# A change to a kernel

A Trainium2 kernel in raw Bass. Each change is traced through the code before it is run; then its result is given, and at the end why.

## The inputs

From the reference program:

~~~python
kernel_name = 'mk_conv_attn_hybrid_d4_conv_nhwc768_r4_2fae20'
~~~

The reference program's inputs, by name, type and shape:

~~~text
x: float32 [4, 16, 16, 192]
L0_conv_in_proj_w: float32 [192, 192]
L0_conv_conv_w: float32 [96, 1, 3, 3]
L0_conv_conv_b: float32 [96]
L0_conv_x_proj_w: float32 [4, 44, 96]
L0_conv_dt_projs_w: float32 [4, 96, 12]
L0_conv_dt_projs_b: float32 [4, 96]
L0_conv_A_logs: float32 [384, 16]
L0_conv_Ds: float32 [384]
L0_conv_out_norm_g: float32 [96]
L0_conv_out_norm_b: float32 [96]
L0_conv_out_proj_w: float32 [192, 96]
L1_conv_w_qkv: float32 [192, 576]
L1_conv_w_out: float32 [192, 192]
L2_attn_w_qkv: float32 [576, 192]
L2_attn_b_qkv: float32 [576]
L2_attn_w_proj: float32 [192, 192]
L2_attn_b_proj: float32 [192]
L2_attn_w_fc1: float32 [768, 192]
L2_attn_b_fc1: float32 [768]
L2_attn_w_fc2: float32 [192, 768]
L2_attn_b_fc2: float32 [192]
L2_attn_g1: float32 [192]
L2_attn_beta1: float32 [192]
L2_attn_g2: float32 [192]
L2_attn_beta2: float32 [192]
L2_attn_scales: float32 [13]
L2_ffn_gate_w: float32 [16, 192]
L2_ffn_w1: float32 [16, 512, 192]
L2_ffn_w2: float32 [16, 192, 512]
L2_ffn_w3: float32 [16, 512, 192]
L2_ffn_sw1: float32 [1024, 192]
L2_ffn_sw2: float32 [192, 1024]
L2_ffn_sw3: float32 [1024, 192]
L3_attn_w_qkv: float32 [192, 576]
L3_attn_b_qkv: float32 [576]
L3_attn_w_out: float32 [192, 192]
L3_attn_b_out: float32 [192]
L3_ffn_Wr: float32 [8, 192]
L3_ffn_Wi: float32 [8, 768, 192]
L3_ffn_bi: float32 [8, 768]
L3_ffn_Wo: float32 [8, 192, 768]
L3_ffn_bo: float32 [8, 192]
~~~

## The kernel

This version passes the check below. Parts that the changes do not touch are left out, as marked.

~~~python
import concourse.bass as bass
from concourse import mybir
from contextlib import ExitStack
F32 = mybir.dt.float32
BF16 = mybir.dt.bfloat16
F16 = mybir.dt.float16
I16 = mybir.dt.int16
I32 = mybir.dt.int32
U32 = mybir.dt.uint32
ALU = mybir.AluOpType
ACT = mybir.ActivationFunctionType
AX = mybir.AxisListType
ds = bass.ds
NB = 4
HW = 16
L = HW * HW
T = NB * L
C = 192
P = 128
CH = C // 2
NT = T // P
BANK = 512
NHALF = T // BANK
MAGIC = 12582912.0
# ... lines 25 to 29 left out
    def ps(self, name, shape, dt=F32):
# ... lines 31 to 47 left out
    def loop(self, i, steps):
        self.start, self.base, self.k, self.steps = self.k, self.k + i * steps, 0, steps
    def end(self, times):
        assert self.k == self.steps, (self.k, self.steps)
        self.base, self.k = 0, self.start + times * self.steps
# ... lines 53 to 57 left out
        self.var, self.std, self.scale, self.out = s("gn_var"), s("gn_std"), s("gn_scale"), s("gn_out")
        sb = lambda n, sh: (buffers or ctx).sb(f"{pre}_{n}", sh)
        self.st = sb("gn_st", [CH, self.N, 6])
        self.mv = sb("gn_mv", [CH, self.N, 2])
# ... lines 62 to 65 left out
        self.rs = sb("gn_rs", [CH, self.N])
    def vector(self, v, src, dst, ps, ready, order=range(2 * NB)):
# ... lines 68 to 92 left out
    def tensor(self, pe, group, ps, ready=None):
# ... lines 94 to 108 left out
        self.mv = ctx.sb("ln_mv", [P, NT, 2])
        self.sd = ctx.sb("ln_sd", [P, NT])
        self.rs = ctx.sb("ln_rs", [P, NT])
    def vector(self, v, use, src, dst, eps, ready=None):
# ... lines 113 to 134 left out
DI = C // 2
NS = 16
RK = C // 16
CG = P // NS
NG = DI // CG
# ... lines 140 to 149 left out
def scan_layer(nc, const, X, D):
    with ExitStack() as stack:
# ... lines 152 to 171 left out
        ps = ctx.ps("ps_l1", [P, 8, BANK])
        d_dram = nc.dram_tensor("scan_d", (KD, DI, T), F32, kind="Internal").ap()
        S = lambda n: ctx.sem(f"l1_{n}")
# ... lines 175 to 181 left out
        constants, diagonal, summed, folded, folded_sb = S("constants"), S("diagonal"), S("summed"), S("folded"), S("folded_sb")
# ... lines 183 to 187 left out
        started, dA_done, du_bc, dBu_done, scanned, weighted, y_added, y_out, weighted_last = (
            S("started"), S("dA_done"), S("du_bc"), S("dBu_done"), S("scanned"), S("weighted"), S("y_added"), S("y_out"),
            S("weighted_last"))
        shifted, x_added = S("shifted"), S("x_added")
        turned, stats, var, std, rstd, normed, back, gate, res_ps, res = (
            S("turned"), S("stats"), S("var"), S("std"), S("rstd"), S("normed"), S("back"), S("gate"), S("res_ps"), S("res"))
        STEPS = 2 * NG
# ... lines 195 to 203 left out
        group = inner.sb("group", [CH, CH])
# ... lines 205 to 209 left out
        before = inner.sb("before_f", [P, P])
# ... lines 211 to 251 left out
                v.tensor_copy(const["identh"][:, :], const["ident"][:, :]).then_inc(constants, 1)
# ... lines 253 to 269 left out
                v.tensor_copy(const["before"][:, :], before[:, :]).then_inc(constants, 1)
# ... lines 271 to 326 left out
        ex_all = ctx.sb("ex", [P, 2, T])
        ex = ex_all[0:DI]
# ... lines 329 to 335 left out
        mv = ctx.sb("l1_mv", [P, NT, 2])
        st = ctx.sb("l1_st", [P, NT, 6])
        sd = ctx.sb("l1_sd", [P, NT])
        rs = ctx.sb("l1_rs", [P, NT])
# ... lines 340 to 349 left out
        with nc.Block() as block:
# ... lines 351 to 459 left out
            def _(act):
                def take(i, j):
                    act.wait_ge(bc_ps, 2 * i + j + 1)
                    act.activation((Bb, Cb)[j][:, ORDER[i], :], banks(4 + 2 * j, 6 + 2 * j), ACT.Copy).then_inc(bc_sb, 1)
# ... lines 464 to 485 left out
                def integer(w, i):
# ... lines 487 to 494 left out
                    act.activation(qw[q_weights[w][1]][:, :] if i == 3 else src, src, ACT.Identity if i in (0, 3) else ACT.Relu,
                                   scale=qw["rc"][0:parts, unit:unit + 1] if i == 0 else (1.0 if i == 1 else -1.0),
                                   bias=qw["steps"][0:parts, i:i + 1]).then_inc(qw["quantised"], 1)
# ... lines 498 to 603 left out
NH = 12
HE = 16
HG = 4
HK = 7
QT = L // P
KN = 11 * HW
PAIR = 6 * HE
NG3 = NH // HG
VPAD = 3 * 32
def neighbour_layer(nc, K, X, D):
    with ExitStack() as stack:
# ... lines 615 to 617 left out
        group = ctx.sb("n_group", [CH, CH])
# ... lines 619 to 627 left out
        V = ctx.sb("n_V", [P, VPAD + NT * NH * P])
        nm = ctx.sb("n_nm", [P, 2, QT, NH])
        nmT = ctx.sb("n_nmT", [P, 2, L], F16)
        PT = ctx.sb("n_PT", [P, 3, 2, KN])
# ... lines 632 to 635 left out
        ps = ctx.ps("ps_l2", [P, 8, BANK])
        S = lambda n: ctx.sem(f"l2_{n}")
# ... lines 638 to 640 left out
        scores, peak, nm_turned, nm_sb, scored, expd, summed = (
            S("scores"), S("peak"), S("nm_turned"), S("nm_sb"), S("scored"), S("expd"), S("summed"))
        o_sb, bc, inverse, normed, o_proj, added = S("o_sb"), S("bc"), S("inverse"), S("normed"), S("o_proj"), S("added")
        QS = HE ** -0.5
        ORDER = (0, 2, 1, 3)
        UNITS = 3 * NH // 2
        HEADS = NB * NH
        GROUPS = NB * NG3
        LAST = HEADS + 6
        values = lambda t0, t1: V[:, VPAD + t0 * NH * P:VPAD + t1 * NH * P].rearrange("p (x c) -> p x c", c=P)
        qspan = lambda b, k: slice(b * L + k * (L - KN), b * L + k * (L - KN) + KN)
        with nc.Block() as block:
# ... lines 653 to 665 left out
            def _(v):
# ... lines 667 to 673 left out
                def take(u):
                    half, j = divmod(u, UNITS)
                    at = slice(half * BANK, (half + 1) * BANK)
                    dst = Kp[0:PAIR, j // 3, at] if j % 3 == 0 else Q[0:PAIR, 2 * (j // 3) + j % 3 - 1, at]
                    v.wait_ge(picked, u + 1)
                    v.tensor_copy(dst, ps[0:PAIR, 4 + u % 4, :]).then_inc(picked_vec, 1)
                def top(n):
                    b, h = divmod(n, NH)
                    v.wait_ge(scores, n + 1)
                    v.tensor_reduce(nm[:, b % 2, :, h], ps[:, n % 2, 0:QT * KN].rearrange("p (q k) -> p q k", q=QT), AX.X, ALU.max,
                                    negate=True).then_inc(peak, 1)
# ... lines 685 to 728 left out
            def _(act):
# ... lines 730 to 733 left out
                def take_high(i):
                    half, o = i // 4, ORDER[i % 4]
                    act.wait_ge(proj, i + 1)
                    act.activation(hi[:, o, half * BANK:(half + 1) * BANK], ps[0:CH, i if i < 4 else 2 + i % 2, :], ACT.Copy,
                                   scale=QS if o < 2 else 1.0).then_inc(high, 1)
                def take(u):
                    half, j = divmod(u, UNITS)
                    at = slice(half * BANK, (half + 1) * BANK)
                    dst = Kp[0:PAIR, j // 3, at] if j % 3 == 0 else Q[0:PAIR, 2 * (j // 3) + j % 3 - 1, at]
                    act.wait_ge(picked, u + 1)
                    act.activation(dst, ps[0:PAIR, 4 + u % 4, :], ACT.Copy).then_inc(picked_act, 1)
# ... lines 745 to 776 left out
            def _(pe):
# ... lines 778 to 785 left out
                def project(i):
                    half, o = i // 4, ORDER[i % 4]
                    if i >= 6:
                        pe.wait_ge(split, i - 1)
                    elif i >= 4:
                        pe.wait_ge(v_sb, i - 1)
                    for c in range(2):
                        mm = pe.matmul(ps[0:CH, i if i < 4 else 2 + i % 2, :], wqk[:, c, o * CH:(o + 1) * CH],
                                       xn[:, c, half * BANK:(half + 1) * BANK], start=(c == 0), stop=(c == 1))
                    mm.then_inc(proj, 1)
# ... lines 796 to 808 left out
                def score(n):
                    b, h = divmod(n, NH)
                    if h % 2 == 0 and b % 2 == 0:
                        u = UNITS * (b // 2) + 3 * (h // 2) + 2
                        pe.wait_ge(picked_act, u // 2 + 1)
                        pe.wait_ge(picked_vec, (u + 1) // 2)
                    if n < 2:
                        pe.wait_ge(v_sb, n + 1)
                        pe.wait_ge(masked, 32)
                    else:
                        pe.wait_ge(peak, n - 1)
                    for q in range(QT):
                        mm = pe.matmul(ps[:, n % 2, q * KN:(q + 1) * KN], Q[:, h, b * L + q * P:b * L + (q + 1) * P],
                                       Kp[:, h // 2, qspan(b, q)], start=True, stop=True)
                    mm.then_inc(scores, 1)
# ... lines 824 to 831 left out
                def score_turned(n):
# ... lines 833 to 837 left out
                    else:
                        pe.wait_ge(expd, n - 1)
# ... lines 840 to 845 left out
                def output(n):
# ... lines 847 to 849 left out
                    if s == 0:
                        if n4 >= 2:
                            pe.wait_ge(o_sb, n4 - 1)
# ... lines 853 to 855 left out
                    pe.wait_ge(expd, n + 1)
# ... lines 857 to 860 left out
                    mm.then_inc(summed, 1)
                def spread_sums(n):
                    pe.wait_ge(o_sb, n + 1)
                    pe.wait_ge(inverse, n)
                    pe.matmul(ps[:, 7, 0:L], spread[:, :], OTr[:, n % 2, :], start=True, stop=True).then_inc(bc, 1)
                def project_out(b):
                    pe.wait_ge(normed, NG3 * (b + 1))
                    pe.wait_ge(added, b)
                    pe.wait_ge(nm_sb, min(b + 2, NB))
# ... lines 870 to 911 left out
EXP_N = 30
CENTRE = 1536.0
(S_N1, S_WQKV, S_QKV, S_ATTN, S_WPROJ, S_SV, S_R1, S_N2, S_WFC1, S_ACT, S_WFC2, S_M2, S_R2) = range(13)
(K_QKV, K_ATTN, K_X0, K_BI, K_CI, K_INV, K_QB, K_CLAMP, K_XC, K_PROJ, K_FC1, K_FC2, K_T0, K_T1, K_CENTRE, K_FLOOR, K_SQUARE) = range(17)
def quantised_layer(nc, K, X, D, ln):
    with ExitStack() as stack:
        ctx = Ctx(nc, stack)
        sc, rc, wqk, wv, wp, w1, w2 = (K["q"][n] for n in ("sc", "rc", "wqk", "wv", "wp", "w1", "w2"))
        U = ctx.sb("q_U", [P, NT, C])
# ... lines 921 to 924 left out
        kf = ctx.sb("q_kf", [P, 17])
        cols = ctx.sb("q_cols", [CH, 2, 2])
        rows = ctx.sb("q_rows", [P, 5, C])
        bqk = ctx.sb("q_bqk", [P, 6])
        b1 = ctx.sb("q_b1", [P, FT])
        XI = ctx.sb("q_XI", [P, P], F16)
        st = ctx.sb("q_st", [P, NT, 6])
        mv = ctx.sb("q_mv", [P, NT, 2])
        sd = ctx.sb("q_sd", [P, NT])
        rs = ctx.sb("q_rs", [P, 2, NT])
        qh = ctx.sb("q_qh", [P, 4, BANK], F16)
        qk = ctx.sb("q_qk", [P, 6 * T], BF16)
        qkb = ctx.sb("q_qkb", [P, 6, L], BF16)
        vh = ctx.sb("q_vh", [P, 2, 2 * C], F16)
        vi = ctx.sb("q_vi", [P, NT * C], BF16)
        lt = ctx.sb("q_lt", [P, 2, QT, L], F16)
        nm = ctx.sb("q_nm", [P, 2, QT])
        xi = ctx.sb("q_xi", [P, 2, QT, L], F16)
        qi = ctx.sb("q_qi", [P, 2, QT * L], F16)
        e2 = ctx.sb("q_e2", [P, 2, QT, L], I16)
        ex = ctx.sb("q_ex", [P, NH, QT, L])
        sums = ctx.sb("q_sums", [P, NH, QT])
        f0 = ctx.sb("q_f0", [P, NH * QT])
        f1 = ctx.sb("q_f1", [P, NH * QT])
        fac = ctx.sb("q_fac", [P, NH, QT])
        pi = ctx.sb("q_pi", [P, 2, QT, L], F16)
        PT = ctx.sb("q_PT", [P, 2, QT, L], BF16)
# ... lines 952 to 954 left out
        hf = ctx.sb("q_hf", [P, 4, BANK])
        hi = ctx.sb("q_hi", [P, FT, T], BF16)
        ps = ctx.ps("ps_l3", [P, 8, BANK])
        S = lambda n: ctx.sem(f"l3_{n}")
        loaded, vec, constants, scaled, stats, var, std, normed, turned_n, centred, n_ready, n_part = (
            S("loaded"), S("vec"), S("constants"), S("scaled"), S("stats"), S("var"), S("std"), S("normed"), S("turned_n"),
# ... lines 961 to 979 stand in the diff
        with nc.Block() as block:
            @block.sync
            def _(sync):
                for dst, src in ((cols, "q_cols"), (rows, "q_rows"), (bqk, "q_bqk"), (b1, "q_b1")):
                    sync.dma_start(dst[:], D[src].partition_broadcast(P) if src == "q_rows" else D[src]).then_inc(loaded, 16)
            @block.gpsimd
# ... lines 986 to 1010 stand in the diff
                def floor_of(col):
                    c = kf[:, col:col + 1]
                    step(v.tensor_scalar(kf[:, K_T0:K_T0 + 1], c, MAGIC, -MAGIC, ALU.add, ALU.add))
                    step(v.tensor_tensor(kf[:, K_T1:K_T1 + 1], kf[:, K_T0:K_T0 + 1], c, ALU.is_gt))
                    step(v.tensor_tensor(c, kf[:, K_T0:K_T0 + 1], kf[:, K_T1:K_T1 + 1], ALU.subtract))
                k = lambda i: kf[:, i:i + 1]
                s = lambda i: sc[:, i:i + 1]
                r = lambda i: rc[:, i:i + 1]
                for t in range(NT):
                    v.bn_stats(st[:, t, :], X[:, t, :]).then_inc(stats, 1)
                for t in range(NT):
                    v.wait_ge(stats, t + 1)
                    v.bn_aggr(mv[:, t, :], st[:, t, :]).then_inc(stats, 1)
                v.wait_ge(stats, 2 * NT)
                v.tensor_scalar(sd[:, :], mv[:, :, 1], 1e-5, None, ALU.add).then_inc(var, 1)
                v.wait_ge(loaded, 64)
                step(v.tensor_scalar(cols[:, :, 0], cols[:, :, 0], rc[0:CH, S_N1:S_N1 + 1], None, ALU.mult))
                v.tensor_scalar(cols[:, :, 1], cols[:, :, 1], rc[0:CH, S_N1:S_N1 + 1], CENTRE, ALU.mult, ALU.add).then_inc(scaled, 1)
# ... lines 1029 to 1036 left out
                for t in range(NT):
                    v.tensor_scalar(N[:, t, :], X[:, t, :], mv[:, t, 0:1], rs[:, 1, t:t + 1], ALU.subtract, ALU.mult).then_inc(normed, 1)
# ... lines 1039 to 1044 left out
                v.tensor_scalar(bqk[:], bqk[:], r(S_QKV), CENTRE, ALU.mult, ALU.add).then_inc(scaled, 1)
                def integers(dst, part, src, steps, at, signal):
                    v.tensor_scalar(part, src, -CENTRE, 127.0, ALU.add, ALU.min).then_inc(steps, 1)
# ... lines 1048 to 1063 left out
                step(v.tensor_scalar(k(K_QB), k(K_INV), -0.5, CENTRE - 0.5, ALU.mult, ALU.add))
                step(v.tensor_scalar(k(K_CLAMP), k(K_X0), float(EXP_N), None, ALU.mult))
                step(v.tensor_scalar(k(K_XC), k(K_X0), -1024.0, None, ALU.max))
                step(v.tensor_scalar(k(K_SQUARE), k(K_XC), CENTRE, k(K_BI), ALU.mult, ALU.add))
                v.tensor_scalar(XI[:, :], K["ident"][:, :], k(K_XC), -1.0, ALU.mult, ALU.mult).then_inc(constants, 1)
                def operand(n):
                    half, o = order[n]
                    v.wait_ge(evac, n + 1)
                    at = o * T + half * BANK
                    integers(qk[:, at:at + BANK], qh[:, n % 4, :], qh[:, n % 4, :], q_part, n + 1, qk_ready)
                def values(n):
                    v.wait_ge(v_proj, n + 1)
                    if n >= 2:
                        v.wait_ge(v_ready, n - 1)
                    v.scalar_tensor_tensor(vh[:, n % 2, :].rearrange("p (t c) -> p t c", t=2), ps[:, LATE[n], 0:2 * C].rearrange("p (t c) -> p t c", t=2),
                                           k(K_QKV), rows[:, 2, :].unsqueeze(1).broadcast_to([P, 2, C]), ALU.mult, ALU.add).then_inc(v_steps, 1)
                    v.wait_ge(v_steps, 2 * n + 1)
# ... lines 1081 to 1139 stand in the diff
                def row(i):
                    return rows[:, i, :].unsqueeze(1).broadcast_to([P, NT, C])
                def requantised(src, unit, add_to, out_unit):
                    step(v.tensor_scalar(src, src, 127.0, -128.0, ALU.min, ALU.max))
                    step(v.tensor_scalar(src, src, MAGIC, -MAGIC, ALU.add, ALU.add))
                    step(v.scalar_tensor_tensor(src, src, s(unit), add_to, ALU.mult, ALU.add))
                    step(v.tensor_scalar(src, src, r(out_unit), 127.0, ALU.mult, ALU.min))
                    step(v.tensor_scalar(src, src, -128.0, MAGIC, ALU.max, ALU.add))
                    step(v.tensor_scalar(add_to, src, -MAGIC, s(out_unit), ALU.add, ALU.mult))
                for n in range(NT // 2):
                    v.wait_ge(o_proj, n + 1)
                    step(v.scalar_tensor_tensor(pj[:, 2 * n * C:2 * (n + 1) * C].rearrange("p (t c) -> p t c", c=C),
                                                ps[:, n, 0:2 * C].rearrange("p (t c) -> p t c", c=C), k(K_PROJ),
                                                rows[:, 3, :].unsqueeze(1).broadcast_to([P, 2, C]), ALU.mult, ALU.add))
                requantised(pj[:, :], S_SV, flat(U), S_R1)
                ln.vector(v, 0, U, N, 1e-6)
# ... lines 1156 to 1159 left out
                for m in range(FT):
                    for half in range(NHALF):
                        src = hf[:, 2 * (m % 2) + half, :]
                        v.wait_ge(gelu, NHALF * m + half + 1)
                        v.tensor_scalar(src, src, r(S_ACT), 127.0, ALU.mult, ALU.min).then_inc(h_steps, 1)
                    for half in range(NHALF):
                        src = hf[:, 2 * (m % 2) + half, :]
                        v.wait_ge(h_steps, 4 * m + half + 1)
                        v.tensor_scalar(src, src, -128.0, MAGIC, ALU.max, ALU.add).then_inc(h_steps, 1)
                    for half in range(NHALF):
                        src = hf[:, 2 * (m % 2) + half, :]
                        v.wait_ge(h_steps, 4 * m + half + 3)
                        v.tensor_scalar(hi[:, m, half * BANK:(half + 1) * BANK], src, -MAGIC, None, ALU.add).then_inc(hq, 1)
                v.wait_ge(hq, FT * NHALF)
                pj3 = pj[:, :].rearrange("p (t c) -> p t c", c=C)
                for half in range(NHALF):
                    for t in range(4 * half, 4 * half + 4):
                        v.wait_ge(down, t + 1)
                        v.scalar_tensor_tensor(pj3[:, t, :], ps[:, 4 + t % 4, 0:C], k(K_FC2), rows[:, 4, :], ALU.mult, ALU.add).then_inc(down_read, 1)
# ... lines 1179 to 1183 left out
            def _(act):
# ... lines 1185 to 1188 left out
                for n in range(2 * NHALF):
                    half, c = divmod(n, 2)
                    act.wait_ge(turned_n, n + 1)
                    act.activation(nh[:, c, half * BANK:(half + 1) * BANK], ps[0:CH, 4 + n, :], ACT.Identity, scale=cols[:, c, 0:1],
                                   bias=cols[:, c, 1:2]).then_inc(centred, 1)
                def evacuate(n):
                    half, o = order[n]
                    act.wait_ge(proj, n + 1)
                    if n >= 4:
                        act.wait_ge(qk_ready, n - 3)
                    act.activation(qh[:, n % 4, :], ps[:, home(n), :], ACT.Identity, scale=kf[:, K_QKV:K_QKV + 1],
                                   bias=bqk[:, o:o + 1]).then_inc(evac, 1)
# ... lines 1201 to 1247 stand in the diff
                ln.scalar(act, 0)
                for c in range(2):
                    act.wait_ge(turned2, c + 1)
                    act.activation(nT[:, c, :], ps[0:CH, 6 + c, :].bitcast(BF16), ACT.Copy).then_inc(n_sb2, 1)
                for n in range(FT * NHALF):
                    act.wait_ge(up, n + 1)
                    act.wait_ge(hq, max(n - 3, 0))
                    act.activation(hf[:, n % 4, :], ps[:, n % 4, :], ACT.Gelu, scale=kf[:, K_FC1:K_FC1 + 1],
                                   bias=b1[:, n // 2:n // 2 + 1]).then_inc(gelu, 1)
            @block.tensor
            def _(pe):
                for half in range(NHALF):
                    for t in range(4 * half, 4 * half + 4):
                        pe.wait_ge(normed, t + 1)
                        for c in range(2):
                            mm = pe.transpose(ps[0:CH, 4 + 2 * half + c, (t % 4) * P:(t % 4 + 1) * P], N[:, t, c * CH:(c + 1) * CH],
                                              K["ident"][:, :])
                            if t % 4 == 3:
                                mm.then_inc(turned_n, 1)
                pe.wait_ge(K["q"]["quantised"], 20)
                def project(n):
                    half, o = order[n]
                    if n < 6:
                        pe.wait_ge(n_ready, 2)
                        if n >= 4:
                            pe.wait_ge(evac, n - 3)
                    else:
                        pe.wait_ge(n_ready, 4)
                        if n >= 10:
                            pe.wait_ge(evac, n - 3)
                    for c in range(2):
                        mm = pe.matmul(ps[:, home(n), :], wqk[:, (c * 6 + o) * P:(c * 6 + o + 1) * P],
                                       nT[:, c, half * BANK:(half + 1) * BANK], start=(c == 0), stop=(c == 1))
                    mm.then_inc(proj, 1)
                def project_values(n):
                    pe.wait_ge(evac, 12)
                    for t in (2 * n, 2 * n + 1):
                        for c in range(2):
                            mm = pe.matmul(ps[:, LATE[n], (t % 2) * C:(t % 2 + 1) * C], nT[:, c, t * P:(t + 1) * P],
                                           wv[:, c * C:(c + 1) * C], start=(c == 0), stop=(c == 1))
                    mm.then_inc(v_proj, 1)
# ... lines 1289 to 1341 stand in the diff
                    for t in range(4):
                        mm = pe.transpose(ps[0:CH, 4 + n, t * P:(t + 1) * P], Os[:, 4 * half + t, c * CH:(c + 1) * CH], K["ident"][:, :])
                    mm.then_inc(o_turned, 1)
                pe.wait_ge(oT_sb, 2 * NHALF)
                for t in range(NT):
                    for c in range(2):
                        mm = pe.matmul(ps[:, t // 2, (t % 2) * C:(t % 2 + 1) * C], OT[:, c, t * P:(t + 1) * P], wp[:, c * C:(c + 1) * C],
# ... lines 1349 to 1375 left out
class Turned:
    def __init__(self, ctx):
        self.turned, self.copied = ctx.sem("uT_turned"), ctx.sem("uT_copied")
    def tensor(self, pe, use, ln, ln_use, U, ps, ident):
        for n in range(4):
# ... lines 1381 to 1384 left out
            mm.then_inc(self.turned, 1)
    def scalar(self, act, use, uT, ps):
        for n in range(4):
            act.wait_ge(self.turned, 4 * use + n + 1)
            act.activation(uT[:, n % 2, (n // 2) * BANK:(n // 2 + 1) * BANK], ps[0:CH, n, :], ACT.Copy).then_inc(self.copied, 1)
# ... lines 1390 to 1394 left out
WS = 256.0
BS = 2 * P
XW = 3 * P
PARTS_X = 3
OVER = (2 * T - 2) // BS
SLOTS = (16 + OVER) * BS
# ... lines 1401 to 1403 left out
def expert_layer(nc, K, X, D, ln, pre, use, routed, tiles, gated, out=None):
# ... lines 1405 to 1423 left out
    STEPS = len(plan)
# ... lines 1425 to 1432 left out
    with ExitStack() as stack:
        ctx = Ctx(nc, stack)
        U = ctx.sb(f"{pre}_U", [P, NT, C])
# ... lines 1436 to 1442 left out
        first = ctx.sb(f"{pre}_first", [P, routed])
# ... lines 1444 to 1450 left out
        both = ctx.sb(f"{pre}_both", [P, NT, routed], BF16)
        comb = ctx.sb(f"{pre}_comb", [P, NT, routed])
        more = ctx.sb(f"{pre}_more", [P, routed])
# ... lines 1454 to 1472 left out
        bias = ctx.sb(f"{pre}_bias", [P, 4, tiles])
# ... lines 1474 to 1479 left out
        o_sb = ctx.sb(f"{pre}_o", [P, 2, 2, C])
# ... lines 1481 to 1483 left out
        ps = ctx.ps(f"ps_{pre}", [P, 8, BANK])
        half_bank = lambda n: ps[:, n, 0:PARTS_X * P].bitcast(F16)
        S = lambda n: ctx.sem(f"{pre}_{n}")
# ... lines 1487 to 1496 left out
        turned, turned_sb, up, activated, h_full, h_high, h_done, down, taken, added = (
# ... lines 1498 to 1504 left out
        with nc.Block() as block:
            @block.sync
            def _(sync):
                def load(w):
# ... lines 1509 to 1513 left out
                    if late is None:
                        rows = lambda n: slice(expert * n, (expert + 1) * n)
                    else:
# ... lines 1517 to 1519 left out
                        rows = lambda n: ds(pick_up * n, n)
                    sync.dma_start(st_a[a][:, :], D[f"{pre}_ua"][rows(CA), :]).then_inc(w_in[a], 16)
                    for half in range(2):
                        sync.dma_start(st_b[a][half * CB:(half + 1) * CB, :], D[f"{pre}_ub"][rows(CB), :]).then_inc(w_in[a], 16)
# ... lines 1524 to 1752 left out
            def _(act):
# ... lines 1754 to 1791 left out
                def take(b):
                    n = plan[b].arg
                    act.wait_ge(down, b + 1)
                    if n >= 2:
                        act.wait_ge(stored[n % 2], 16 * (n // 2))
                    act.activation(o_sb[:, n % 2, :, :], ps[:, 6 + b % 2, :].rearrange("p (i c) -> p i c", i=2)[:, :, 0:C], ACT.Copy,
                                   scale=1 / WS).then_inc(taken, 1)
# ... lines 1799 to 1846 left out
                def turn(b):
                    n = plan[b].arg
                    pe.wait_ge(x_in[n % 3], 16 * (n // 3 + 1))
                    if n >= 2:
                        pe.wait_ge(turned_sb, n - 1)
                    for part in range(PARTS_X):
                        for i in range(2):
                            mm = pe.transpose(half_bank(4 + n % 2)[:, part * BS + i * P:part * BS + (i + 1) * P],
                                              xg[n % 3][:, i, part * P:(part + 1) * P], K["identh"][:, :])
                    mm.then_inc(turned, 1)
# ... lines 1857 to 1940 left out
def attention_layer(nc, K, X, D, ln, tr, use):
    with ExitStack() as stack:
        ctx = Ctx(nc, stack)
        U = ctx.sb("a_U", [P, NT, C])
# ... lines 1945 to 1949 left out
        rows = ctx.sb("a_rows", [P, 2, C])
        qk = ctx.sb("a_qk", [CH, 4, T])
        vt = ctx.sb("a_v", [P, NT, C])
        nm = ctx.sb("a_nm", [P, NT])
        sums = ctx.sb("a_sums", [P, NT])
        rs = ctx.sb("a_rs", [P, NT])
        Pr = ctx.sb("a_P", [P, 2, QT, L])
        Pn = ctx.sb("a_Pn", [P, 2, QT, L])
        PT = ctx.sb("a_PT", [P, 2, QT, L])
        OT = ctx.sb("a_OT", [CH, 2, 2, L])
        ps = ctx.ps("ps_l5", [P, 8, BANK])
        S = lambda n: ctx.sem(f"l5_{n}")
        loaded, biased, proj, evac, vals, v_sb = S("loaded"), S("biased"), S("proj"), S("evac"), S("vals"), S("v_sb")
        scores, peak, expd, norm, normed, turned, turned_sb, out_ps, out_sb, res_ps, res = (
            S("scores"), S("peak"), S("expd"), S("norm"), S("normed"), S("turned"), S("turned_sb"), S("out_ps"), S("out_sb"),
            S("res_ps"), S("res"))
# ... lines 1966 to 2102 left out
        X = ctx.sb("X", [P, NT, C])
        K = {"ident": ctx.sb("ident", [P, P]), "identb": ctx.sb("identb", [P, P], BF16), "identh": ctx.sb("identh", [P, P], F16),
             "before": ctx.sb("before", [P, P], BF16), "all": ctx.sb("all", [P, P], BF16),
             "scratch_x": nc.dram_tensor("scratch_x", (SLOTS, XW), F16, kind="Internal").ap(),
             "scratch_y": nc.dram_tensor("scratch_y", (SLOTS, C), F32, kind="Internal").ap(),
             "q": {"sc": ctx.sb("q_sc", [P, 13]), "rc": ctx.sb("q_rc", [P, 13]), "steps": ctx.sb("q_steps", [P, 4]),
                   "wqk": ctx.sb("q_wqk", [CH, 2 * 6 * P], BF16), "wv": ctx.sb("q_wv", [CH, 2 * C], BF16),
# ... lines 2110 to 2155 left out
    row = np.arange(PAIR)
    head, part, e = row // (3 * HE), row // HE % 3, row % HE
    picks = []
    for at in range(3):
# ... lines 2160 to 2162 left out
    for at in range(3):
# ... lines 2164 to 2223 left out
    o["first"] = con(np.tile(BS * np.arange(16, dtype=np.float32), (P, 1)))
# ... lines 2225 to 2243 left out
~~~

## The check

Each version is built for the chip and then run in the instruction-level simulator with its race detector on. The run must end, and the outputs must be finite and agree with the reference within bounds. A version can fail by a data race, a semaphore race, a deadlock, NaN or inf, wrong values, a read of memory that it has not written, or a refusal by the build. The simulator fills memory that was never written with NaN and refuses most reads of bytes that still belong to an earlier tile.

## Change 1, to the kernel above

~~~diff
--- before.py
+++ after.py
@@ -961,19 +961,22 @@
             S("centred"), S("n_ready"), S("n_part"))
         proj, evac, q_part, qk_ready, v_proj, v_steps, v_ready = (
             S("proj"), S("evac"), S("q_part"), S("qk_ready"), S("v_proj"), S("v_steps"), S("v_ready"))
-        taken, pool_past = S("taken"), S("pool_past")
+        taken = S("taken")
         scores, shifted, clipped, negmax, diff, quot, rest, expo, square, expd, factor = (
             S("scores"), S("shifted"), S("clipped"), S("negmax"), S("diff"), S("quot"), S("rest"),
             S("expo"), S("square"), S("expd"), S("factor"))
         prob, turned, turned_sb, summed, o_sb = S("prob"), S("turned"), S("turned_sb"), S("summed"), S("o_sb")
         o_turned, oT_sb, o_proj = S("o_turned"), S("oT_sb"), S("o_proj")
         normed2, turned2, n_sb2 = S("normed2"), S("turned2"), S("n_sb2")
-        act_past, h_steps = S("act_past"), S("h_steps")
+        h_steps = S("h_steps")
         up, gelu, hq, down, down_read = S("up"), S("gelu"), S("hq"), S("down"), S("down_read")
         identb = K["identb"]
         flat = lambda a: a[:, :, :].rearrange("p a b -> p (a b)")
         Os_flat = flat(Os)
-        SLOTS = NH + 2
+        HEADS = NB * NH
+        GROUP = NH // 2
+        LAG = 10
+        STEPS = HEADS + LAG + 2
         LATE = (2, 3, 4, 7)
         order = [(half, o) for half in range(NHALF) for o in range(6)]
         home = lambda n: n % 4 if n < 6 else LATE[n % 4]
@@ -986,25 +989,19 @@
             def _(pool):
                 def take(b, group):
                     for o in (group, 3 + group):
-                        pool.sem_inc(pool_past, 1)
-                        pool.tensor_copy(qkb[:, o, :], qk[:, ds(b * L + o * T, L)]).then_inc(taken, 1)
-                def powers(b, more):
-                    for h in range(NH):
-                        pool.wait_ge(quot, b * NH + h + 1)
-                        pool.wait_ge(expd, (b * NH + max(h - 1, 0)) * QT)
-                        pool.sem_inc(pool_past, 1)
-                        pool.tensor_scalar(e2[:, h % 2, :, :].rearrange("p q k -> p (q k)"), qi[:, h % 2, :], -128.0,
-                                           (127 + EXP_N + CENTRE) * 128.0, ALU.mult, ALU.add).then_inc(expo, 1)
-                        if more and h % HG == HG - 1:
-                            pool.wait_ge(scores, b * NH + h + 1)
-                            take(b + 1, h // HG)
+                        pool.tensor_copy(qkb[:, o, :], qk[:, b * L + o * T:b * L + o * T + L]).then_inc(taken, 1)
                 pool.wait_ge(qk_ready, 6)
                 for group in range(3):
                     take(0, group)
-                powers(0, True)
-                with pool.Fori(1, NB - 1) as b:
-                    powers(b, True)
-                powers(NB - 1, False)
+                for h in range(HEADS):
+                    pool.wait_ge(quot, h + 1)
+                    if h >= 2:
+                        pool.wait_ge(expd, (h - 1) * QT)
+                    pool.tensor_scalar(e2[:, h % 2, :, :].rearrange("p q k -> p (q k)"), qi[:, h % 2, :], -128.0,
+                                       (127 + EXP_N + CENTRE) * 128.0, ALU.mult, ALU.add).then_inc(expo, 1)
+                    if h % HG == HG - 1 and h < HEADS - NH:
+                        pool.wait_ge(scores, h + 1)
+                        take(h // NH + 1, h % NH // HG)
             @block.vector
             def _(v):
                 step = Chain(v, vec)
@@ -1081,59 +1078,65 @@
                     integers(vi[:, 2 * n * C:2 * (n + 1) * C], vh[:, n % 2, :], vh[:, n % 2, :], v_steps, 2 * n + 2, v_ready)
                 for n in range(6):
                     operand(n)
-                def slots(b, first, second):
-                    pb = b - 1
-                    for n in range(SLOTS):
-                        h, g, e = n, n - 1, n - 2
-                        if first and h < NH:
-                            v.wait_ge(shifted, b * NH + h + 1)
-                            v.tensor_scalar(lt[:, h % 2, :, :], lt[:, h % 2, :, :], CENTRE + 127.0, CENTRE - 128.0, ALU.min,
-                                            ALU.max).then_inc(clipped, 1)
-                            v.wait_ge(clipped, b * NH + h + 1)
-                            v.tensor_reduce(nm[:, h % 2, :], lt[:, h % 2, :, :], AX.X, ALU.max, negate=True).then_inc(negmax, 1)
-                            v.wait_ge(negmax, b * NH + h + 1)
-                            v.wait_ge(rest, b * NH + max(h - 1, 0))
-                            for q in range(QT):
-                                v.tensor_scalar(xi[:, h % 2, q, :], lt[:, h % 2, q, :], nm[:, h % 2, q:q + 1], k(K_CLAMP), ALU.add,
-                                                ALU.max).then_inc(diff, 1)
-                        if second and 0 <= g < NH:
-                            v.wait_ge(turned, pb * NH + g + 1)
-                            v.wait_ge(summed, pb * NH + max(g - 1, 0))
-                            v.tensor_scalar(PT[:, g % 2, :, :], ps[:, 2 + g % 2, 0:L].bitcast(F16).rearrange("p (k q) -> p k q", k=QT),
-                                            -CENTRE, None, ALU.add).then_inc(turned_sb, 1)
-                        if first and n >= 2:
-                            v.wait_ge(square, b * NH + e + 1)
-                            v.wait_ge(expo, b * NH + e + 1)
-                            if second:
-                                v.wait_ge(prob, (pb * NH + e + 1) * QT)
-                            for q in range(QT):
-                                v.scalar_tensor_tensor(ex[:, e, q, :], ps[:, 5 + e % 2, q * L:(q + 1) * L], k(K_CI), e2[:, e % 2, q, :].bitcast(BF16),
-                                                       ALU.add, ALU.mult, accum_out=sums[:, e, q:q + 1]).then_inc(expd, 1)
-                        if first and not second and 1 <= n < 7:
-                            operand(5 + n)
-                        if first and not second and 7 <= n < 11:
-                            values(n - 7)
-                    if first:
-                        v.wait_ge(expd, (b + 1) * NH * QT)
-                        sf = sums[:, :, :].rearrange("p h q -> p (h q)")
-                        step(v.reciprocal(f0[:, :], sf))
-                        step(v.tensor_scalar(f0[:, :], f0[:, :], 2.0 ** 32, None, ALU.mult))
-                        step(v.tensor_scalar(f1[:, :], f0[:, :], MAGIC, -MAGIC, ALU.add, ALU.add))
-                        step(v.tensor_tensor(f0[:, :], f1[:, :], f0[:, :], ALU.is_gt))
-                        step(v.tensor_tensor(f1[:, :], f1[:, :], f0[:, :], ALU.subtract))
-                        v.tensor_scalar(fac[:, :, :].rearrange("p h q -> p (h q)"), f1[:, :], 2.0 ** -25, None, ALU.mult).then_inc(factor, 1)
+                def start(h):
+                    v.wait_ge(shifted, h + 1)
+                    v.tensor_scalar(lt[:, h % 2, :, :], lt[:, h % 2, :, :], CENTRE + 127.0, CENTRE - 128.0, ALU.min,
+                                    ALU.max).then_inc(clipped, 1)
+                    v.wait_ge(clipped, h + 1)
+                    v.tensor_reduce(nm[:, h % 2, :], lt[:, h % 2, :, :], AX.X, ALU.max, negate=True).then_inc(negmax, 1)
+                    v.wait_ge(negmax, h + 1)
+                    if h >= 2:
+                        v.wait_ge(rest, h - 1)
+                    for q in range(QT):
+                        v.tensor_scalar(xi[:, h % 2, q, :], lt[:, h % 2, q, :], nm[:, h % 2, q:q + 1], k(K_CLAMP), ALU.add,
+                                        ALU.max).then_inc(diff, 1)
+                def take_turned(g):
+                    v.wait_ge(turned, g + 1)
+                    if g >= 2:
+                        v.wait_ge(summed, g - 1)
+                    v.tensor_scalar(PT[:, g % 2, :, :], ps[:, 2 + g % 2, 0:L].bitcast(F16).rearrange("p (k q) -> p k q", k=QT),
+                                    -CENTRE, None, ALU.add).then_inc(turned_sb, 1)
+                def exponential(e):
+                    v.wait_ge(square, e + 1)
+                    v.wait_ge(expo, e + 1)
+                    if e >= NH:
+                        v.wait_ge(prob, (e - NH + 1) * QT)
+                    for q in range(QT):
+                        v.scalar_tensor_tensor(ex[:, e % NH, q, :], ps[:, 5 + e % 2, q * L:(q + 1) * L], k(K_CI), e2[:, e % 2, q, :].bitcast(BF16),
+                                               ALU.add, ALU.mult, accum_out=sums[:, e % NH, q:q + 1]).then_inc(expd, 1)
+                def factors(j):
+                    v.wait_ge(expd, (j + 1) * GROUP * QT)
+                    if j >= 2:
+                        v.wait_ge(prob, (j - 1) * GROUP * QT)
+                    at = slice((j % 2) * GROUP * QT, (j % 2 + 1) * GROUP * QT)
+                    sf = sums[:, :, :].rearrange("p h q -> p (h q)")[:, at]
+                    step(v.reciprocal(f0[:, at], sf))
+                    step(v.tensor_scalar(f0[:, at], f0[:, at], 2.0 ** 32, None, ALU.mult))
+                    step(v.tensor_scalar(f1[:, at], f0[:, at], MAGIC, -MAGIC, ALU.add, ALU.add))
+                    step(v.tensor_tensor(f0[:, at], f1[:, at], f0[:, at], ALU.is_gt))
+                    step(v.tensor_tensor(f1[:, at], f1[:, at], f0[:, at], ALU.subtract))
+                    v.tensor_scalar(fac[:, :, :].rearrange("p h q -> p (h q)")[:, at], f1[:, at], 2.0 ** -25, None, ALU.mult).then_inc(factor, 1)
                 step(v.tensor_scalar(rows[:, 2, :], rows[:, 2, :], r(S_QKV), CENTRE, ALU.mult, ALU.add))
-                slots(0, True, False)
-                for row, unit in ((0, S_N2), (1, S_N2), (3, S_SV), (4, S_M2)):
-                    step(v.tensor_scalar(rows[:, row, :], rows[:, row, :], r(unit), None, ALU.mult))
-                for t in range(NT):
-                    step(v.tensor_scalar(U[:, t, :], X[:, t, :], mv[:, t, 0:1], rs[:, 0, t:t + 1], ALU.subtract, ALU.mult))
-                with v.Fori(1, NB) as b:
-                    step.loop(b - 1, 5)
-                    slots(b, True, True)
-                step.end(NB - 1)
-                slots(NB, False, True)
-                v.wait_ge(factor, NB)
+                for n in range(STEPS):
+                    if n < HEADS:
+                        start(n)
+                    if 0 <= n - LAG - 1 < HEADS:
+                        take_turned(n - LAG - 1)
+                    if 0 <= n - 2 < HEADS:
+                        exponential(n - 2)
+                        if (n - 2) % GROUP == GROUP - 1:
+                            factors((n - 2) // GROUP)
+                    if 1 <= n < 7:
+                        operand(5 + n)
+                    if 7 <= n < 11:
+                        values(n - 7)
+                    if 12 <= n < 12 + NT:
+                        t = n - 12
+                        step(v.tensor_scalar(U[:, t, :], X[:, t, :], mv[:, t, 0:1], rs[:, 0, t:t + 1], ALU.subtract, ALU.mult))
+                    if n == 24:
+                        for row, unit in ((0, S_N2), (1, S_N2), (3, S_SV), (4, S_M2)):
+                            step(v.tensor_scalar(rows[:, row, :], rows[:, row, :], r(unit), None, ALU.mult))
+                v.wait_ge(factor, 2 * NB)
                 def clip_round(dst, src, signal):
                     step(v.tensor_scalar(src, src, 127.0, -128.0, ALU.min, ALU.max))
                     return v.tensor_scalar(dst, src, MAGIC, -MAGIC, ALU.add, ALU.add).then_inc(signal, 1)
@@ -1201,47 +1204,50 @@
                 act.wait_ge(scaled, 2)
                 for n in range(6):
                     evacuate(n)
-                def shift(b, h):
-                    act.wait_ge(scores, b * NH + h + 1)
-                    act.wait_ge(diff, (b * NH + max(h - 1, 0)) * QT)
+                def shift(h):
+                    act.wait_ge(scores, h + 1)
+                    if h >= 2:
+                        act.wait_ge(diff, (h - 1) * QT)
                     act.activation(lt[:, h % 2, :, :].rearrange("p q k -> p (q k)"), ps[:, h % 2, :], ACT.Identity,
                                    scale=kf[:, K_ATTN:K_ATTN + 1], bias=kf[:, K_CENTRE:K_CENTRE + 1]).then_inc(shifted, 1)
-                def slots(b, first, second):
-                    pb = b - 1
-                    if second:
-                        act.wait_ge(factor, pb + 1)
-                    if first:
-                        shift(b, 0)
-                    for n in range(SLOTS):
-                        h, g = n, n - 1
-                        if first and h + 1 < NH:
-                            shift(b, h + 1)
-                        if second and h < NH:
-                            act.wait_ge(turned, pb * NH + max(h - 1, 0))
-                            for q in range(QT):
-                                act.activation(pi[:, h % 2, q, :], ex[:, h, q, :], ACT.Identity, scale=fac[:, h, q:q + 1],
-                                               bias=kf[:, K_FLOOR:K_FLOOR + 1]).then_inc(prob, 1)
-                        if first and 0 <= g < NH:
-                            act.wait_ge(rest, b * NH + g + 1)
-                            act.activation(ps[:, 5 + g % 2, :], ps[:, 5 + g % 2, :], ACT.Square,
-                                           bias=kf[:, K_SQUARE:K_SQUARE + 1]).then_inc(square, 1)
-                        if first and h < NH:
-                            act.wait_ge(diff, (b * NH + h + 1) * QT)
-                            act.wait_ge(rest, b * NH + max(h - 1, 0))
-                            act.wait_ge(expo, b * NH + max(h - 1, 0))
-                            act.activation(qi[:, h % 2, :], xi[:, h % 2, :, :].rearrange("p q k -> p (q k)"), ACT.Identity,
-                                           scale=kf[:, K_INV:K_INV + 1], bias=kf[:, K_QB:K_QB + 1]).then_inc(quot, 1)
-                        if first and not second and n < 6:
-                            evacuate(6 + n)
-                    if second:
-                        act.wait_ge(summed, (pb + 1) * NH)
-                        act.sem_inc(act_past, 1)
-                        act.activation(Os_flat[:, ds(pb * QT * C, QT * C)], ps[:, 4, 0:QT * C], ACT.Copy).then_inc(o_sb, 1)
+                def weigh(p):
+                    if p % GROUP == 0:
+                        act.wait_ge(factor, p // GROUP + 1)
+                    if p >= 2:
+                        act.wait_ge(turned, p - 1)
+                    for q in range(QT):
+                        act.activation(pi[:, p % 2, q, :], ex[:, p % NH, q, :], ACT.Identity, scale=fac[:, p % NH, q:q + 1],
+                                       bias=kf[:, K_FLOOR:K_FLOOR + 1]).then_inc(prob, 1)
+                def squares(g):
+                    act.wait_ge(rest, g + 1)
+                    act.activation(ps[:, 5 + g % 2, :], ps[:, 5 + g % 2, :], ACT.Square,
+                                   bias=kf[:, K_SQUARE:K_SQUARE + 1]).then_inc(square, 1)
+                def quotient(h):
+                    act.wait_ge(diff, (h + 1) * QT)
+                    if h >= 2:
+                        act.wait_ge(rest, h - 1)
+                        act.wait_ge(expo, h - 1)
+                    act.activation(qi[:, h % 2, :], xi[:, h % 2, :, :].rearrange("p q k -> p (q k)"), ACT.Identity,
+                                   scale=kf[:, K_INV:K_INV + 1], bias=kf[:, K_QB:K_QB + 1]).then_inc(quot, 1)
+                def take_sums(b):
+                    act.wait_ge(summed, (b + 1) * NH)
+                    act.activation(Os_flat[:, b * QT * C:(b + 1) * QT * C], ps[:, 4, 0:QT * C], ACT.Copy).then_inc(o_sb, 1)
                 act.wait_ge(constants, 1)
-                slots(0, True, False)
-                with act.Fori(1, NB) as b:
-                    slots(b, True, True)
-                slots(NB, False, True)
+                shift(0)
+                for n in range(STEPS):
+                    if n + 1 < HEADS:
+                        shift(n + 1)
+                    if n > LAG + NH and (n - LAG - 2) % NH == 0:
+                        take_sums((n - LAG - 2) // NH - 1)
+                    if 0 <= n - LAG < HEADS:
+                        weigh(n - LAG)
+                    if 0 <= n - 1 < HEADS:
+                        squares(n - 1)
+                    if n < HEADS:
+                        quotient(n)
+                    if n < 6:
+                        evacuate(6 + n)
+                take_sums(NB - 1)
                 for n in range(2 * NHALF):
                     act.wait_ge(o_turned, n + 1)
                     act.activation(OT[:, n % 2, (n // 2) * BANK:(n // 2 + 1) * BANK], ps[0:CH, 4 + n, :], ACT.Copy).then_inc(oT_sb, 1)
@@ -1289,53 +1295,63 @@
                 for n in range(6):
                     project(n)
                 pe.wait_ge(constants, 1)
-                def slots(b, first, second):
-                    pb = b - 1
-                    for n in range(SLOTS + 1):
-                        h, r, g, e = n, n - 1, n - 1, n - 2
-                        if first and h < NH:
-                            if not second and h < 2:
-                                pe.wait_ge(evac, 6)
-                            if second or h >= 2:
-                                pe.wait_ge(shifted, b * NH + h - 1)
-                            if h % HG == 0:
-                                pe.wait_ge(taken, b * 6 + 2 * (h // HG) + 2)
-                            at = slice(32 * (h % HG), 32 * (h % HG) + HE)
-                            for q in range(QT):
-                                mm = pe.matmul(ps[:, h % 2, q * L:(q + 1) * L],
-                                               qkb[at, h // HG, q * P:(q + 1) * P], qkb[at, 3 + h // HG, :], start=True, stop=True)
-                            mm.then_inc(scores, 1)
-                        if second and 0 <= g < NH:
-                            pe.wait_ge(prob, (pb * NH + g + 1) * QT)
-                            pe.wait_ge(turned_sb, pb * NH + max(g - 1, 0))
-                            for kt in range(QT):
-                                for q in range(QT):
-                                    mm = pe.transpose(ps[:, 2 + g % 2, 0:L].bitcast(F16)[:, kt * L + q * P:kt * L + (q + 1) * P],
-                                                      pi[:, g % 2, q, kt * P:(kt + 1) * P], K["identh"][:, :])
-                            mm.then_inc(turned, 1)
-                        if first and 0 <= r < NH:
-                            pe.wait_ge(quot, b * NH + r + 1)
-                            pe.wait_ge(expd, (b * NH + max(r - 1, 0)) * QT)
-                            pe.matmul(ps[:, 5 + r % 2, :], K["identh"][:, :], xi[:, r % 2, :, :].rearrange("p q k -> p (q k)"), start=True, stop=False)
-                            pe.matmul(ps[:, 5 + r % 2, :], XI[:, :], qi[:, r % 2, :], start=False, stop=True).then_inc(rest, 1)
-                        if second and 0 <= e < NH:
-                            pe.wait_ge(turned_sb, pb * NH + e + 1)
-                            if e == 0:
-                                pe.wait_ge(o_sb, pb)
-                            for q in range(QT):
-                                for kt in range(QT):
-                                    mm = pe.matmul(ps[:, 4, q * C + e * HE:q * C + (e + 1) * HE], PT[:, e % 2, kt, q * P:(q + 1) * P],
-                                                   vi[:, ds(pb * QT * C + kt * C + e * HE, HE)], start=(kt == 0), stop=(kt == QT - 1))
-                            mm.then_inc(summed, 1)
-                        if first and not second and n < 6:
-                            project(6 + n)
-                        if first and not second and 6 <= n < 10:
-                            project_values(n - 6)
-                slots(0, True, False)
-                pe.wait_ge(v_ready, 4)
-                with pe.Fori(1, NB) as b:
-                    slots(b, True, True)
-                slots(NB, False, True)
+                def score(h):
+                    group = h % NH // HG
+                    if h < 2:
+                        pe.wait_ge(evac, 6)
+                    else:
+                        pe.wait_ge(shifted, h - 1)
+                    if h % HG == 0:
+                        pe.wait_ge(taken, h // NH * 6 + 2 * group + 2)
+                    at = slice(32 * (h % HG), 32 * (h % HG) + HE)
+                    for q in range(QT):
+                        mm = pe.matmul(ps[:, h % 2, q * L:(q + 1) * L],
+                                       qkb[at, group, q * P:(q + 1) * P], qkb[at, 3 + group, :], start=True, stop=True)
+                    mm.then_inc(scores, 1)
+                def turn(g):
+                    pe.wait_ge(prob, (g + 1) * QT)
+                    if g < 2:
+                        pe.wait_ge(v_ready, g + 1)
+                    else:
+                        pe.wait_ge(turned_sb, g - 1)
+                    for kt in range(QT):
+                        for q in range(QT):
+                            mm = pe.transpose(ps[:, 2 + g % 2, 0:L].bitcast(F16)[:, kt * L + q * P:kt * L + (q + 1) * P],
+                                              pi[:, g % 2, q, kt * P:(kt + 1) * P], K["identh"][:, :])
+                    mm.then_inc(turned, 1)
+                def remainder(r):
+                    pe.wait_ge(quot, r + 1)
+                    if r >= 2:
+                        pe.wait_ge(expd, (r - 1) * QT)
+                    pe.matmul(ps[:, 5 + r % 2, :], K["identh"][:, :], xi[:, r % 2, :, :].rearrange("p q k -> p (q k)"), start=True, stop=False)
+                    pe.matmul(ps[:, 5 + r % 2, :], XI[:, :], qi[:, r % 2, :], start=False, stop=True).then_inc(rest, 1)
+                def weighted(e):
+                    b, h = divmod(e, NH)
+                    pe.wait_ge(turned_sb, e + 1)
+                    if h == 0:
+                        pe.wait_ge(v_ready, max(b + 1, 3))
+                        if b:
+                            pe.wait_ge(o_sb, b)
+                    for q in range(QT):
+                        for kt in range(QT):
+                            at = b * QT * C + kt * C + h * HE
+                            mm = pe.matmul(ps[:, 4, q * C + h * HE:q * C + (h + 1) * HE], PT[:, e % 2, kt, q * P:(q + 1) * P],
+                                           vi[:, at:at + HE], start=(kt == 0), stop=(kt == QT - 1))
+                    mm.then_inc(summed, 1)
+                score(0)
+                for n in range(STEPS):
+                    if n + 1 < HEADS:
+                        score(n + 1)
+                    if 0 <= n - LAG - 1 < HEADS:
+                        turn(n - LAG - 1)
+                    if 0 <= n - 1 < HEADS:
+                        remainder(n - 1)
+                    if 0 <= n - LAG - 2 < HEADS:
+                        weighted(n - LAG - 2)
+                    if n < 6:
+                        project(6 + n)
+                    if 6 <= n < 10:
+                        project_values(n - 6)
                 pe.wait_ge(o_sb, NB)
                 for n in range(2 * NHALF):
                     half, c = divmod(n, 2)
~~~

### Trace

1. The diff, in its order.
   - Declarations: semaphores `pool_past` and `act_past` go. `SLOTS` becomes `HEADS` = 48, `GROUP` = 6, `LAG` = 10, `STEPS` = 60.
   - Pool: three unrolled/Fori passes become one loop over 48 heads. It touches `qkb`, `e2`, `qi`, `taken`, `expo`.
   - Vector: `slots` becomes `start`, `take_turned`, `exponential` and `factors`. Factors go by half-batches of 6 heads into halves of `f0`, `f1`, `fac`. The `U` and `rows` work moves inside the loop.
   - Scalar: `shift`, `weigh`, `squares`, `quotient`, `take_sums`, with 48-head indices.
   - Tensor: `score` runs one head early; `turn`, `remainder`, `weighted`. The wait on `v_ready` 4 is replaced by finer waits. PSUM banks are 0/1 scores, 2/3 transposes, 4 sums, 5/6 remainders.

2. Trips. At step n the queues hold:
   - PE: score(n+1), turn(n-11), remainder(n-1), weighted(n-12).
   - ACT: shift(n+1), take_sums, weigh(n-10), squares(n-1), quotient(n).
   - DVE: start(n), take_turned(n-11), exponential(n-2), factors.

   The last are turn(47) at 58, weighted(47) at 59 and weigh(47) at 57, all inside 60 steps. All heads 0..47 are covered.

3. Do scores and `lt` recycle safely? score(h) writes bank h%2 after `shifted, h - 1`, so shift(h-2) has read it. For h<2, `evac, 6` frees banks 0 and 1, last used by project(4) and project(5). shift(h) rewrites `lt[h%2]` after `diff, (h - 1) * QT`, so start(h-2) has finished both of its diffs. That same count covers `nm[h%2]`, since start(h) waits for shift(h). Closed.

4. `xi`, `qi`, `e2` and banks 5/6.
   - start(h) writes `xi[h%2]` after `rest, h - 1`. remainder(h-2) is done, and it had waited for `quot` h-1, so quotient(h-2) has read too.
   - quotient(h) waits `rest` and `expo` at h-1, the two readers of `qi`.
   - Pool writes `e2[h%2]` after `expd, (h - 1) * QT`, so exponential(h-2) is over.
   - remainder(r) waits for the same count before bank 5+r%2. Squares wait `rest`; exponential waits `square`.

   With h=14, `expd` 26 means exponentials 0..12 are complete. All closed.

5. Half-batch factors. factors(j) follows exponential(6j+5) and waits `expd, (j + 1) * GROUP * QT`: j=0 gives 12, two per head for six heads. The `at` slice is 0:12 or 12:24, and `fac` holds 24 columns, so head p reads column pair p%12. Could factors(2) overwrite `fac[0:12]` in use? It waits `prob` 12, which is heads 0..5 weighed. `f1` is protected through the same chain, because those weighs waited for `factor` 1. exponential(12) rewrites `sums` and `ex` slot 0 after `prob` 2; factors(0)'s reciprocal was already waited through the chained steps. weigh(6) waits `factor` 2. Eight increments meet `v.wait_ge(factor, 2 * NB)`.

6. Does the factor path deadlock? weigh(6j) is at ACT step 6j+10. factors(j) is at DVE step 6j+7, which needs squares(6j+5) at ACT step 6j+6 and shift(6j+7) at ACT step 6j+6. Both precede. factors(j) for j≥2 needs weigh(6j-7), ACT step 6j+3. exponential(e) needs weigh(e-12), ACT step e-2, while DVE is at e+2. No cycle.

7. Same-step crossings. ACT step n squares(n-1) needs PE's remainder(n-1) in step n. Before it PE has score(n+1), needing shift(n-1), and turn(n-11), needing weigh(n-11) of ACT step n-1. remainder(n-1) needs quotient(n-1) and exponential(n-3), DVE step n-1. That DVE step needs turn(n-12), PE step n-1, and remainder(n-3). Each edge points backwards. Closed.

8. Bank 4 hand-over. take_sums fires for n=24, 36, 48, as n=12 fails `n > LAG + NH`, and once after the loop. At n=24 it waits `summed` 12, given by weighted(11) at PE step 23. PE step 24's weighted(12) waits `o_sb` 1. ACT's only prior work in that step is shift(25), needing score(25), issued first in PE step 24. The fourth call covers batch 3, so `o_sb` reaches 4 for `pe.wait_ge(o_sb, NB)`.

9. Early projections. project(6..11) go to banks 4, 7, 2, 3, 4, 7; PE has already waited `evac` 6. project_values at PE steps 6..9 waits `evac` 12. evacuate(11) at ACT step 5 needs project(11) at PE step 5 and `qk_ready` 8, from operand(7) at DVE step 2. values(0..3) are at DVE steps 7..10, after PE steps 6..9. No cycle.

10. The removed `pe.wait_ge(v_ready, 4)` guarded three things. Bank 2 (values 0) and bank 3 (values 1) are now covered by `v_ready, g + 1` in turn(0) and turn(1). Bank 4 (values 2) is covered by `max(b + 1, 3)` before weighted(0). `vi` for batch b is tiles 2b and 2b+1, written by values(b), covered by b+1; batch 3 waits for 4, which also frees bank 7 before the later transposes. Closed.

11. `pi`, `PT` and banks 2/3. weigh(p) waits `turned, p - 1`; turn(g) waits `turned_sb, g - 1`; take_turned(g) waits `summed, g - 1`, so weighted(g-2) has read `PT`. At g=2 each count is 1. Closed.

12. Pool copies. take for h=3 writes group 0 of batch 1 after `scores` 4; score(12) waits `taken` 6+2 = 8. score(20) waits 12, delivered after h=11. h=35 yields take(3, 2), the last. Does take(2, ·) read `qk` too early, since only `qk_ready` 6 is awaited? It sits at h=15, behind `expd` 28, signalled by exponential(13) at DVE step 15; operand(11) is at step 6. The Trainium skill (VectorE among the strict-FIFO engines on the TensorE page) keeps the DVE queue in order, and exponential(13) itself follows many completed chained steps issued after operand(11), from factors(0) onward. Closed by `pool.wait_ge(expd, (h - 1) * QT)`.

13. Moved `U` and `rows` work. n=12..19 gives t=0..7; `mv` and `rs` are written before the loop. Rows 0, 1, 3, 4 are scaled once at n=24, row 2 before the loop. Loop variable `row` is rebound by the later `def row`. The chain needs no `loop`/`end`, as no Fori remains here. Whether `U` shares bytes lies in its own `ctx.sb` allocation, which stands separately.

14. After the loop, transposes reuse banks 4..7. Banks 5/6 are safe because turn(47) waited for weigh(47), which waited for `factor` 8 and so every `expd`. Banks 2/3 are safe through `turned_sb` 48. New slices are static and in range: `Os_flat` ends at 4·2·192 = 1536 = NT·C, and `vi` at 1536.

15. Operand kinds, engines and dtypes stay as they were; no buffer grows. The riskiest new access is the half-batch reuse of `fac` and `sums`, closed by `v.wait_ge(prob, (j - 1) * GROUP * QT)` and the waits in `exponential`. No fault was found, so a pass is forecast.

Verdict before the run: it passes the check (chance of passing: 88 in 100).

### Result

The version passed the check. It also gave the right result on a Trainium2 chip.

## Why change 1 passed

A near version failed with a data race:

~~~text
PsumBankConflict: PSUM bank conflict (core 0): Activation READ(ps_l3) and the earlier PE WRITE(ps_l3) both use PSUM bank 4, partitions 0-31, and nothing orders them: the earlier instruction is PE instruction #1488 and engine Activation is only synchronized with PE instructions through #1484.
Prior Instruction I-6430 :  PE Matmult out=[dt.float32@ps_l3_set+2416:[[4096, 128], [1, 16]]] in=[dt.bfloat16@q_vi_set+1520:[[1536, 128], [1, 16]], dt.bfloat16@q_PT_set+896:[[1024, 128], [1, 128]]] start_tensor_calc=False stop_tensor_calc=True tile_size=(128, 128) tile_position=(0, 0)  update:S[l3_summed]++1
[cut]
~~~

From that version to this one:

~~~diff
--- before.py
+++ after.py
@@ -1353,5 +1353,4 @@
                     if 6 <= n < 10:
                         project_values(n - 6)
-                weighted(HEADS - 1)
                 pe.wait_ge(o_sb, NB)
                 for n in range(2 * NHALF):
~~~

Bank 4 is the tightest hand-over. PE's `weighted` fills it for twelve heads, then `take_sums` copies it out. `act.wait_ge(summed, (b + 1) * NH)` is a bare count, so it works only if each head increments `summed` once. The loop does this: `0 <= n - LAG - 2 < HEADS` with 60 steps covers heads 0 to 47, the last at n = 59, so the count 48 means all 48 heads are done. For earlier batches `pe.wait_ge(o_sb, b)` keeps the next head 0 out of the bank.

The near version had `weighted(HEADS - 1)` again after the loop. The first run of head 47 already brought `summed` to 48, so `take_sums(3)` could read while the second run wrote; `pe.wait_ge(o_sb, NB)` came only after it.

The message fits. Column 2416 is 4·512 + 192 + 11·16, and `q_vi` 1520 is 3·384 + 192 + 176: batch 3, head 11, the last of a call's four matmuls. Activation was synchronized through #1484, four matmuls short of #1488.

The deciding rule, two engines unordered on one bank and quadrant, is in the message and the Trainium skill's PSUM page, which describes a hardware error. The near version on a chip: not run.

The trace in hindsight. The forecast was right. Steps 2 and 8 decided it: head 47 runs once, at n = 59, and `summed` 48 therefore ends batch 3. Step 14 has one false statement: "weigh(47), which waited for `factor` 8". Since 47 % 6 = 5, weigh(47) has no such wait; weigh(42) takes it, earlier in the same Activation queue, so banks 5 and 6 remain covered. Step 12 rests on Vector queue order: the largest printed `qk_ready` wait before the take is 8, so no printed wait names operand(11); the pass shows the checker accepts this. Step 13 leaves the place of `U` to its allocation: `U = ctx.sb("q_U", [P, NT, C])` is printed, but the body of `sb` is left out. Step 9 leans on partly omitted `integers`. The chip's right result speaks for this version as run there.

To carry over. When a looped producer is unrolled with a lag and its consumer waits on a plain count, check that the loop plus any trailing calls issues each item exactly once, because an extra call writes the PSUM bank after the consumer's count is already met.
